# A change to a kernel

A Trainium2 kernel in Tile. Each change is traced through the code before it is run; then its result is given, and at the end why.

## The inputs

From the reference program:

~~~python
kernel_name = 'mk_cond_resid_d1_seqx_r4_d36b50'
def setup_inputs(seed: int=0):
    np.random.seed(seed)
    _w = jnp.asarray
    def _rec_inputs():
        import jax
        import jax.numpy as jnp
        _rk = jax.random.key(seed)
        x = -0.0005207 + 1.001 * jax.random.normal(jax.random.fold_in(_rk, 1), (8, 512, 256), jnp.float32)
        _lenS = 512 - jax.random.randint(jax.random.fold_in(_rk, 7), (8,), 0, max(1, 512 // 4) + 1, jnp.int32)
        _lenS2 = 512 - jax.random.randint(jax.random.fold_in(_rk, 8), (8,), 0, max(1, 512 // 4) + 1, jnp.int32)
        fside_Bx8_0 = jax.random.uniform(jax.random.fold_in(_rk, 11), (8, 8), jnp.float32, 0.0, 0.556406)
        condB_sharedgateprob = jax.random.uniform(jax.random.fold_in(_rk, 12), (8,), jnp.float32, 0.0, 0.794948)
        return (x, fside_Bx8_0, condB_sharedgateprob)
    x, fside_Bx8_0, condB_sharedgateprob = _rec_inputs()
    def _L0_cond_setup():
        import jax, jax.numpy as jnp
        import numpy as np
        E, B, S, D, F = (8, 2, 256, 256, 1024)
        key = jax.random.key(seed)
        ks = jax.random.split(key, 9)
        sc_d = 1.0 / np.sqrt(D)
        sc_f = 1.0 / np.sqrt(F)
        hidden_states = jax.random.normal(ks[0], (B, S, D), dtype=jnp.float32)
        gating_probs = jax.nn.softmax(jax.random.normal(ks[1], (B, E), dtype=jnp.float32), axis=-1)
        shared_gate_prob = jax.nn.sigmoid(jax.random.normal(ks[2], (B, 1), dtype=jnp.float32))
        Wg = jax.random.normal(ks[3], (E, D, F), dtype=jnp.float32) * sc_d
        Wu = jax.random.normal(ks[4], (E, D, F), dtype=jnp.float32) * sc_d
        Wd = jax.random.normal(ks[5], (E, F, D), dtype=jnp.float32) * sc_f
        Sg = jax.random.normal(ks[6], (D, F), dtype=jnp.float32) * sc_d
        Su = jax.random.normal(ks[7], (D, F), dtype=jnp.float32) * sc_d
        Sd = jax.random.normal(ks[8], (F, D), dtype=jnp.float32) * sc_f
        return {'hidden_states': hidden_states, 'gating_probs': gating_probs, 'shared_gate_prob': shared_gate_prob, 'Wg': Wg, 'Wu': Wu, 'Wd': Wd, 'Sg': Sg, 'Su': Su, 'Sd': Sd}
    _L0_cond_all = _L0_cond_setup()
    _L0_cond_in = {k: v for k, v in _L0_cond_all.items() if k in ('Wg', 'Wu', 'Wd', 'Sg', 'Su', 'Sd')}
    del _L0_cond_all
    return {'x': x, 'fside_Bx8_0': fside_Bx8_0, 'condB_sharedgateprob': condB_sharedgateprob, 'L0_cond_Wg': _L0_cond_in['Wg'], 'L0_cond_Wu': _L0_cond_in['Wu'], 'L0_cond_Wd': _L0_cond_in['Wd'], 'L0_cond_Sg': _L0_cond_in['Sg'], 'L0_cond_Su': _L0_cond_in['Su'], 'L0_cond_Sd': _L0_cond_in['Sd']}
~~~

## The kernel

This version passes the check below.

~~~python
from contextlib import ExitStack
import concourse.bass as bass
import concourse.tile as tile
from concourse import mybir
from concourse.bass import ts
from concourse.masks import make_identity
from concourse._compat import with_exitstack
F32 = mybir.dt.float32
AF = mybir.ActivationFunctionType
ALU = mybir.AluOpType
PSUM = bass.MemoryType.PSUM
@with_exitstack
def kernel_body(
    ctx: ExitStack,
    tc: tile.TileContext,
    x: bass.AP,
    gates: bass.AP,
    shared_gate: bass.AP,
    Wg: bass.AP,
    Wu: bass.AP,
    Wd: bass.AP,
    Sg: bass.AP,
    Su: bass.AP,
    Sd: bass.AP,
    out: bass.AP,
):
    nc = tc.nc
    B, S, D = x.shape
    E, _, F = Wg.shape
    P = 128
    HS = S // 2
    NT = S // P
    NE = E + 1
    NR = 4
    NH = B // NR
    C8 = (0.0, 0.5, -0.5, 1.0, -1.0, 2.0, -2.0, 4.0)
    CD = (0.0, 1.0, -1.0, 2.0)
    const = ctx.enter_context(tc.tile_pool(name="const", bufs=1))
    wpool = ctx.enter_context(tc.tile_pool(name="w", bufs=5))
    upool = ctx.enter_context(tc.tile_pool(name="u", bufs=4))
    fpool = ctx.enter_context(tc.tile_pool(name="wf", bufs=4))
    xpool = ctx.enter_context(tc.tile_pool(name="x4", bufs=4))
    vpool = ctx.enter_context(tc.tile_pool(name="v", bufs=3))
    pdpool = ctx.enter_context(tc.tile_pool(name="pd", bufs=4))
    hpool = ctx.enter_context(tc.tile_pool(name="h", bufs=5))
    sumpool = ctx.enter_context(tc.tile_pool(name="sum", bufs=9))
    tpool = ctx.enter_context(tc.tile_pool(name="t", bufs=1))
    apool = ctx.enter_context(tc.tile_pool(name="ap", bufs=1))
    vspool = ctx.enter_context(tc.tile_pool(name="vs", bufs=5))
    spool = ctx.enter_context(tc.tile_pool(name="s", bufs=3))
    dpool = ctx.enter_context(tc.tile_pool(name="d", bufs=5))
    udpool = ctx.enter_context(tc.tile_pool(name="ud", bufs=2))
    iopool = ctx.enter_context(tc.tile_pool(name="io", bufs=2))
    dram = ctx.enter_context(
        tc.tile_pool(name="dram", bufs=1, space=bass.MemoryType.DRAM)
    )
    ps_g = ctx.enter_context(tc.tile_pool(name="ps_g", bufs=3, space=PSUM))
    ps_o = ctx.enter_context(tc.tile_pool(name="ps_o", bufs=1, space=PSUM))
    ps_s = ctx.enter_context(tc.tile_pool(name="ps_s", bufs=1, space=PSUM))
    ident = const.tile([P, P], F32, name="ident")
    make_identity(nc, ident)
    gp = nc.gpsimd
    ve = nc.vector
    paced = [False]
    def behind_in_order(ins, name):
        tc.add_manual_dep(
            ins.ins, name,
            mybir.DependencyInfo(
                mybir.DependencyClass.NoSync, mybir.DependencyReason.DATA
            ),
        )
    def transfer(to, at):
        ins = nc.sync.dma_start(to, at)
        if paced[0]:
            traced = reversed(nc.cur_bb.bb.instructions)
            product = next(i for i in traced if i.engine == mybir.EngineType.PE)
            behind_in_order(ins, product.name)
    def mm(to, w, b, start):
        nc.tensor.matmul(to, w, b, start=start, stop=True, skip_group_check=True)
    def weights(e):
        return (Wg[e], Wu[e], Wd[e]) if e < E else (Sg, Su, Sd)
    coef = const.tile([P, NE, B], F32, name="coef")
    gt = const.tile([P, B, E], F32, name="gt")
    sgt = const.tile([P, B], F32, name="sgt")
    def load_gates():
        transfer(
            gt.rearrange("p b e -> p (b e)"),
            gates.rearrange("b e -> (b e)").partition_broadcast(P),
        )
        transfer(sgt, shared_gate.partition_broadcast(P))
    def make_coef():
        rest = const.tile([P, B], F32, name="rest")
        gp.tensor_scalar(rest, sgt, -1.0, 1.0, ALU.mult, ALU.add)
        for e in range(E):
            gp.tensor_tensor(coef[:, e, :], gt[:, :, e], rest, ALU.mult)
        gp.tensor_copy(coef[:, E, :], sgt)
    def new_po(name):
        return ps_o.tile([P, S], F32, tag="po", name=name)
    def new_stage(name):
        return ps_s.tile([P, S], F32, tag="st", name=name)
    def staged(name, at, c, shape=None):
        st = new_stage(name)
        to = st if shape is None else shape(st)
        if c == 1.0:
            nc.scalar.copy(to, at)
        else:
            nc.scalar.mul(to, at, c)
        return to
    def new_g(m, name):
        return ps_g.tile([P, S], F32, tag=f"g{m}", name=name)
    zero = const.tile([P, P], mybir.dt.bfloat16, name="zero")
    def touch(bank):
        nc.tensor.matmul(
            bank.rearrange("p (t d) -> p t d", t=NT), zero,
            zero.unsqueeze(1).to_broadcast([P, NT, P]), start=True, stop=True,
        )
    def touch_banks():
        banks = [
            pool.tile([P, S], F32, tag=tag, name=f"touch{tag}{k}")
            for pool, tag, n in (
                (ps_g, "g0", 3), (ps_g, "g1", 3), (ps_o, "po", 1)
            )
            for k in range(n)
        ]
        ve.memset(zero, 0.0)
        warm = const.tile([P, 1], F32, name="warm")
        nc.scalar.activation(warm, ident[:, 0:1], AF.Silu)
        for bank in banks:
            touch(bank)
    hub_dram, form_dram = {}, {}
    hub, raw_x = {}, {}
    def dram_tile(name, shape):
        return dram.tile(shape, F32, tag=name, name=name)
    def first_rows(rows):
        for b in range(NR):
            if b % 2 == 0:
                odd = iopool.tile([P, 2, S], F32, tag="io", name=f"xo{b}_0")
            A = apool.tile([P, S], F32, tag=f"accb{b}", name=f"xa{b}_0")
            B = odd[:, b % 2]
            raw_x[b] = A, B
            xv = hub[b] = apool.tile([P, S], F32, tag=f"accB{b}", name=f"xv{b}_0")
            for k in (1, 0):
                pt = (new_po if b % 2 and not k else lambda name: new_g(0, name))(f"ptx{b}_{k}")
                at = pt.rearrange("d (l t h) -> d t h l", l=4, h=32)
                for t in range(NT):
                    nc.tensor.transpose(at[:, t], rows[b][:, t, ts(k, P)], ident)
                nc.scalar.copy(raw_x[b][k], pt)
                if k == 1:
                    continue
                for s in range(2):
                    c = C8[2 * b + s]
                    if c == 0.0:
                        ve.tensor_copy(xv[:, ts(s, HS)], pt[:, ts(s, HS)])
                    else:
                        ve.scalar_tensor_tensor(
                            xv[:, ts(s, HS)], B[:, ts(s, HS)], -c,
                            pt[:, ts(s, HS)], ALU.mult, ALU.add,
                        )
            to = hub_dram[0, b] = dram_tile(f"xd0_{b}", [P, 2, S])
            transfer(to[:, 0], xv)
            transfer(to[:, 1], B)
            yield
    def first_forms():
        for b, b2, k in FORMS_0:
            i, js = (2 * b, (2 * b + 1,)) if b2 == b else (2 * b + k, (2 * b2, 2 * b2 + 1))
            n, name = len(js), f"f{b}{b2}{k}"
            v = vpool.tile([P, n, HS], F32, tag="v", name=f"v{name}")
            vb = xpool.tile([P, 2, n, HS], F32, tag="x4", name=f"vb{name}")
            def staged_x(r):
                st = new_stage(f"x{r}{name}")[:, : n * HS]
                return st.rearrange("p (j s) -> p j s", j=n)
            vi, vj = half(hub[b], i % 2), hub[b2].rearrange("p (j s) -> p j s", j=2)
            st = staged_x(0)
            nc.scalar.copy(st, vi.unsqueeze(1).to_broadcast([P, n, HS]))
            ve.tensor_tensor(v, st, vj[:, 2 - n :], ALU.subtract)
            for r in range(2):
                st = staged_x(1 + r)
                for q, j in enumerate(js):
                    d = C8[i] - C8[j]
                    nc.scalar.mul(
                        st[:, q], half(raw_x[b if r else b2][1], (i if r else j) % 2),
                        -d if r else d,
                    )
                ve.tensor_tensor(vb[:, r], st, v, ALU.subtract if r else ALU.add)
            at = form_dram[0, (b, b2, k)] = dram_tile(f"xf0_{b}{b2}{k}", [P, 3, n, HS])
            transfer(at[:, 0], v)
            transfer(at[:, 1:3], vb)
            yield
    class Unit:
        pass
    units = []
    for h in range(NH):
        for e in range(NE):
            u = Unit()
            u.n, u.h, u.e = len(units), h, e
            u.opens, u.closes = e == 0, e == NE - 1
            u.name = f"{h}_{e}"
            u.WR, u.WD, u.Pt, u.Dt, u.rows, u.cols, u.HB, u.X = ({} for _ in range(8))
            u.UD, u.V, u.S, u.at = {}, {}, {}, {}
            units.append(u)
    def half(t, s):
        return t[:, ts(s, HS)]
    def load_weights(u, b):
        t = u.WR[b] = wpool.tile([P, 2, 2, 2, P], F32, tag="w", name=f"w{u.name}_{b}")
        for m in range(2):
            transfer(
                t[:, m].rearrange("p k j f -> p k (j f)"),
                weights(u.e)[m][:, ts(b, 2 * P)].rearrange("(k p) f -> p k f", p=P),
            )
    def make_at(u, b):
        t = u.WR[b]
        first = 1 if C8[2 * b] == 0.0 else 0
        st = new_stage(f"at{u.name}_{b}").rearrange("p (m j f) -> p m j f", m=2, j=2)
        for j in range(first, 2):
            nc.scalar.mul(st[:, :, j], t[:, :, 0, j], C8[2 * b + j])
        at = t[:, :, 1]
        if u.n == 0 and b < NR - 1:
            at = fpool.tile([P, 2, 2, P], F32, tag="wf", name=f"at{b}_0")
            if first:
                nc.scalar.copy(at[:, :, 0], t[:, :, 1, 0])
        u.at[b] = at
        ve.tensor_tensor(at[:, :, first:], st[:, :, first:], t[:, :, 1, first:], ALU.add)
    def settle_at(u):
        for b in range(NR - 1):
            to = u.WR[b][:, :, 1]
            nc.scalar.copy(to, u.at[b])
            u.at[b] = to
    def load_d(u, b):
        t = u.WD[b] = dpool.tile([P, 2, D], F32, tag="wd", name=f"wd{u.name}_{b}")
        transfer(
            t,
            weights(u.e)[2][2 * b * P : (2 * b + 2) * P].rearrange("(c p) d -> p c d", p=P),
        )
    def make_ad(u, b):
        t = u.WD[b]
        if CD[b] != 0.0:
            st = staged(
                f"ad{u.name}_{b}", t[:, :, :P], CD[b],
                lambda st: st[:, : 2 * P].rearrange("p (c d) -> p c d", c=2),
            )
            ve.tensor_tensor(t[:, :, P:], st, t[:, :, P:], ALU.add)
    def form_d(u, b, b2):
        made = u.UD[b, b2] = udpool.tile(
            [P, 2, 3, P], F32, tag="ud", name=f"ud{u.name}_{b}{b2}"
        )
        U = made[:, :, 0]
        gp.tensor_tensor(U, u.WD[b][:, :, P:], u.WD[b2][:, :, P:], ALU.subtract)
        d = CD[b] - CD[b2]
        if d != 1.0:
            gp.tensor_scalar(U, U, 1.0 / d, 0.0, ALU.mult, ALU.add)
        for r, row in enumerate((b, b2)):
            gp.tensor_tensor(made[:, :, 1 + r], U, u.WD[row][:, :, :P], ALU.subtract)
    accs = [{} for _ in range(NH)]
    def tile_of(h, key):
        accs[h][key] = apool.tile(
            [P, S], F32, tag=f"acc{key[0]}{key[1]}", name=f"acc{key[0]}{key[1]}_{h}"
        )
        return accs[h][key]
    def put(h, key, bank, s):
        acc = accs[h]
        if key not in acc:
            if s == 1.0:
                nc.scalar.copy(tile_of(h, key), bank)
            else:
                nc.scalar.mul(tile_of(h, key), bank, s)
        elif s == 1.0:
            ve.tensor_add(acc[key], bank, acc[key])
        elif s == -1.0:
            ve.tensor_sub(acc[key], acc[key], bank)
        else:
            ve.scalar_tensor_tensor(acc[key], bank, s, acc[key], ALU.mult, ALU.add)
    takes = []
    def taken(ins):
        if takes:
            behind_in_order(ins, takes[-1])
        takes.append(ins.ins.name)
    class Task:
        def __init__(self, u, kind, b, b2=None, k=None):
            self.u, self.kind, self.b, self.b2, self.k = u, kind, b, b2, k
            self.plain = u.n == 0 and (b2 < NR - 1 if kind == "C" else kind == "S" and b < 3)
            self.name = f"{kind}{b}{'' if b2 is None else b2}{'' if k is None else k}_{u.name}"
            self.kept = kind == "H" and (u.n == 0 or u.n == 1 and b < 2)
            self.bank, self.other = {}, {}
            if kind == "C":
                self.i, self.js = 2 * b + k, (2 * b2, 2 * b2 + 1)
                self.key = b, b2, k
            elif kind == "S":
                self.i, self.js = 2 * b, (2 * b + 1,)
                self.key = b, b, 0
            self.w = P * len(self.js) if kind != "H" else 0
        def load(self):
            u = self.u
            if self.kind == "H":
                if not self.kept:
                    t = xpool.tile([P, 2, S], F32, tag="x4", name=f"xv{self.name}")
                    transfer(t, hub_dram[u.h, self.b])
                    self.xv = t[:, 0], t[:, 1]
                return
            if self.plain:
                return
            n = len(self.js)
            self.v = vpool.tile([P, n, HS], F32, tag="v", name=f"v{self.name}")
            self.vb = xpool.tile([P, 2, n, HS], F32, tag="x4", name=f"vb{self.name}")
            at = form_dram[u.h, self.key]
            transfer(self.v, at[:, 0])
            transfer(self.vb, at[:, 1:3])
        def form_u(self):
            u, n = self.u, len(self.js)
            if self.plain:
                return
            at_i = u.at[self.b][:, :, self.i % 2]
            t = self.U = upool.tile([P, 2, n, P], F32, tag="u", name=f"u{self.name}")
            st = new_stage(f"su{self.name}").rearrange("p (q m f) -> p m q f", m=2, q=2)
            for q, j in enumerate(self.js):
                d = C8[self.i] - C8[j]
                if d == 1.0:
                    nc.scalar.copy(st[:, :, q], at_i)
                else:
                    nc.scalar.mul(st[:, :, q], at_i, 1.0 / d)
            for q, j in enumerate(self.js):
                d = C8[self.i] - C8[j]
                at_j = u.at[j // 2][:, :, j % 2]
                ve.scalar_tensor_tensor(
                    t[:, :, q], at_j, -1.0 / d, st[:, :, q], ALU.mult, ALU.add
                )
        def form_w(self, r):
            u, n = self.u, len(self.js)
            if self.plain:
                return
            if n == 1:
                if r == 0:
                    t = self.Ws = fpool.tile([P, 2, 2, P], F32, tag="wf", name=f"w{self.name}")
                    gp.tensor_tensor(
                        t, self.U.to_broadcast([P, 2, 2, P]),
                        u.WR[self.b][:, :, 0], ALU.subtract,
                    )
                    self.W = t[:, :, 0:1], t[:, :, 1:2]
                return
            if r == 0:
                self.W = []
            t = fpool.tile([P, 2, 2, P], F32, tag="wf", name=f"w{self.name}_{r}")
            a_i = u.WR[self.b][:, :, 0, self.i % 2].unsqueeze(2).to_broadcast([P, 2, 2, P])
            gp.tensor_tensor(
                t, self.U, a_i if r == 0 else u.WR[self.b2][:, :, 0], ALU.subtract
            )
            self.W.append(t)
        def seed(self, m):
            if self.kind == "H":
                return
            u = self.u
            if self.kind == "S":
                if m == 0:
                    return
                bank = self.bank[0] = new_g(1, f"b{self.name}")
                if self.plain:
                    return
                p = u.Pt[self.b]
                bank = bank.rearrange("p (m s) -> p m s", m=2)
                nc.scalar.copy(bank, p[:, :, HS:])
                ve.tensor_sub(bank, bank, p[:, :, :HS])
                return
            bank = self.bank[m] = new_g(m, f"b{self.name}_{m}")
            if self.plain:
                return
            nc.scalar.copy(bank, u.Pt[self.b2][:, m])
            pi = u.Pt[self.b][:, m, ts(self.k, HS)]
            bank = bank.rearrange("p (j s) -> p j s", j=2)
            ve.tensor_sub(bank, bank, pi.unsqueeze(1).to_broadcast([P, 2, HS]))
        def alone(self):
            u, b = self.u, self.b
            self.seed(1)
            self.other[0] = new_g(1, f"o{self.name}")
            for k in (1, 0):
                for bank, s in ((self.bank[0], 0), (self.other[0], 1)):
                    for n in range(2):
                        mm(
                            half(bank, n), u.WR[b][:, n, k, 1 - s],
                            half(raw_x[b][k], s), n == 0 and k == 1,
                        )
            for r in range(2):
                self.stage2(1, r)
        def stage1(self, m):
            u = self.u
            if self.kind == "H":
                if self.kept:
                    self.xv = hub[self.b], raw_x[self.b][1]
                t, xv = u.WR[self.b], self.xv
                bank = self.bank[m] = new_g(m, f"b{self.name}_{m}")
                for j in range(2):
                    mm(half(bank, j), t[:, m, 0, j], half(xv[0], j), j == 0)
                if m == 0:
                    u.Pt[self.b] = pdpool.tile([P, 2, S], F32, tag="P", name=f"P{self.name}")
                    u.Dt[self.b] = pdpool.tile([P, 2, S], F32, tag="D", name=f"D{self.name}")
                nc.scalar.copy(u.Pt[self.b][:, m], bank)
            elif self.kind == "S":
                if m:
                    return
                bank = self.bank[0]
                for n in range(2):
                    if self.plain:
                        mm(
                            half(bank, n), u.WR[self.b][:, n, 0, 1],
                            half(raw_x[self.b][0], 0), n == 0,
                        )
                    else:
                        mm(half(bank, n), self.U[:, n, 0], self.v[:, 0], False)
            else:
                bank = self.bank[m]
                for q in range(2):
                    if self.plain:
                        mm(
                            half(bank, q), u.WR[self.b2][:, m, 0, q],
                            half(raw_x[self.b][0], self.k), q == 0,
                        )
                    else:
                        mm(half(bank, q), self.U[:, m, q], self.v[:, q], False)
        def take(self, m):
            if self.kind == "C":
                other = self.other[m] = new_g(m, f"o{self.name}_{m}")
                if not self.plain:
                    taken(ve.tensor_sub(other, self.u.Dt[self.b2][:, m], self.bank[m]))
            elif self.kind == "S" and m and not self.plain:
                bank, other = self.bank[0], self.other[0]
                taken(ve.tensor_sub(
                    other.rearrange("p (m s) -> p m s", m=2),
                    self.u.Dt[self.b][:, :, HS:],
                    bank.rearrange("p (m s) -> p m s", m=2),
                ))
        def silu(self, bank):
            s = spool.tile([P, S], F32, tag="sg", name=f"sg{self.name}_{nc.next_id() if False else len(sgs)}")
            sgs.append(0)
            nc.scalar.activation(s, bank, AF.Silu)
            return s
        def row(self):
            u, b = self.u, self.b
            if b not in u.rows:
                u.rows[b] = sumpool.tile([P, 2, S], F32, tag="sum", name=f"r{b}_{u.name}")
            return u.rows[b]
        def feature(self, to, s, row, bank):
            b = NR * self.u.h + row
            ve.scalar_tensor_tensor(
                to, s, coef[:, self.u.e, b : b + 1], bank, ALU.mult, ALU.mult
            )
        def stage2(self, m, r):
            u, b, b2 = self.u, self.b, self.b2
            if self.kind == "H":
                if r:
                    return
                t, xv, bank = u.WR[b], self.xv, self.bank[m]
                for j in range(2):
                    mm(half(bank, j), u.at[b][:, m, j], half(xv[1], j), False)
                if m == 0:
                    self.sg = self.silu(bank)
                else:
                    R = self.row()
                    diag = R.rearrange("p e (h s) -> p (e h) s", h=2)[:, 0:4:3]
                    self.feature(
                        diag, self.sg.rearrange("p (h s) -> p h s", h=2), b,
                        bank.rearrange("p (h s) -> p h s", h=2),
                    )
                nc.scalar.copy(u.Dt[b][:, m], bank)
            elif self.kind == "S":
                if m == 0:
                    return
                bank = self.other[0] if r == 0 else self.bank[0]
                for n in range(2):
                    if self is tasks[0]:
                        pass
                    elif self.plain:
                        for k in range(r, 2):
                            mm(
                                half(bank, n), u.WR[b][:, n, k, r],
                                half(raw_x[b][k], 1 - r), n == 0 and k == 0,
                            )
                    else:
                        mm(half(bank, n), self.W[r][:, n, 0], self.vb[:, r, 0], False)
                if r == 1 and not self.plain:
                    as2 = bank.rearrange("p (m s) -> p m s", m=2)
                    ve.tensor_add(as2, as2, u.Dt[b][:, :, :HS])
                s = spool.tile([P, S], F32, tag="sg", name=f"sg{self.name}_{r}")[:, :HS]
                nc.scalar.activation(s, half(bank, 0), AF.Silu)
                R = self.row()
                self.feature(half(R[:, r], 1 - r), s, b, half(bank, 1))
            else:
                bank = self.other[m] if r == 0 else self.bank[m]
                if self.plain and r == 0:
                    for k in range(2):
                        mm(bank, u.WR[b][:, m, k, self.k], raw_x[b2][k], k == 0)
                for q in range(2):
                    if not self.plain:
                        mm(half(bank, q), self.W[r][:, m, q], self.vb[:, r, q], False)
                    elif r == 1:
                        mm(
                            half(bank, q), u.WR[b2][:, m, 1, q],
                            half(raw_x[b][1], self.k), False,
                        )
                if r == 1 and not self.plain:
                    as2 = bank.rearrange("p (j s) -> p j s", j=2)
                    ve.tensor_add(
                        as2, as2,
                        u.Dt[b][:, m, ts(self.k, HS)].unsqueeze(1).to_broadcast([P, 2, HS]),
                    )
                if m == 0:
                    s = spool.tile([P, S], F32, tag="sg", name=f"sg{self.name}_{r}")
                    nc.scalar.activation(s, bank, AF.Silu)
                    self.other["s", r] = s
                    return
                s = self.other["s", r]
                for key in ((b, b2), (b2, b)):
                    if key not in u.HB:
                        u.HB[key] = hpool.tile(
                            [P, 2, S], F32, tag="h", name=f"h{key[0]}{key[1]}_{u.name}"
                        )
                if r == 0:
                    self.feature(u.HB[b, b2][:, self.k], s, b2, bank)
                else:
                    self.feature(
                        u.HB[b2, b][:, :, ts(self.k, HS)],
                        s.rearrange("p (j s) -> p j s", j=2), b,
                        bank.rearrange("p (j s) -> p j s", j=2),
                    )
        def finish(self):
            u, b, b2 = self.u, self.b, self.b2
            if self.kind != "C" or self.k == 0:
                return
            if last(u) and (b, b2) in PLAIN:
                return
            t = u.X[b, b2] = tpool.tile([P, 2, S], F32, tag="t", name=f"X{b}{b2}_{u.name}")
            for q in range(2):
                st = new_stage(f"sx{b}{b2}{q}_{u.name}")
                nc.scalar.copy(st, u.HB[b2, b][:, q])
                ve.tensor_sub(t[:, q], st, u.HB[b, b2][:, q])
            for what in (("c", b2, (b, b2)), ("c", b, (b2, b)), ("r", b, (b, b2)), ("r", b2, (b2, b))):
                sums.append((u, *what))
    sgs = []
    sums = []
    def add_sum():
        u, which, n, at = sums.pop(0)
        if which == "r":
            gp.tensor_tensor(u.rows[n], u.rows[n], u.HB[at], ALU.add)
            return
        first = n not in u.cols
        if first:
            u.cols[n] = sumpool.tile([P, 2, S], F32, tag="sum", name=f"c{n}_{u.name}")
        gp.tensor_tensor(
            u.cols[n], u.rows[n] if first else u.cols[n], u.HB[at], ALU.add
        )
    def flush_sums(u, n):
        while any(w is u and k == n for w, _, k, _ in sums):
            add_sum()
    kept = {}
    def keep(u, key):
        kept[u.h, key] = dram_tile(f"kept{u.h}{key[0]}{key[1]}", [P, S])
        transfer(kept[u.h, key], accs[u.h][key])
    def carried_dram(u, name, b, b2):
        key = u.h, (name, b, b2)
        if key not in kept:
            kept[key] = dram_tile(f"k{u.h}{name}{b}{b2}", [P, S])
        return kept[key]
    def load_carried(u, name, b, b2):
        n = f"{name}{b}{b2}_{u.name}"
        if last(u) and name == "R" and b2 == 3:
            t = wpool.tile([P, 2, S], F32, tag="w", name=n)[:, 0]
        elif last(u) and name == "R" and b == 1:
            t = dpool.tile([P, S], F32, tag="wd", name=n)
        else:
            t = vspool.tile([P, S], F32, tag="vs", name=n)
        u.V[name, b, b2] = t
        if not u.opens:
            transfer(t, carried_dram(u, name, b, b2))
    def last(u):
        return u.closes and u.h + 1 == NH
    def closing(u, b, b2):
        return last(u) and (b, b2) not in PLAIN
    def pair(u, b, b2):
        d = CD[b] - CD[b2]
        bank = {}
        def fill(name, added):
            bank[name] = new_po(f"{name}{b}{b2}_{u.name}")
            bank["clear", name] = u.opens or (added and not closing(u, b, b2))
            if not bank["clear", name]:
                nc.scalar.copy(bank[name], u.V[name, b, b2])
        def products(name, form, at):
            o, t = bank[name], u.V[name, b, b2]
            for n in range(2):
                mm(o, u.UD[b, b2][:, n, form], at()[:, n], bank["clear", name] and n == 0)
            if not closing(u, b, b2):
                if bank["clear", name] and not u.opens:
                    ve.tensor_add(t, o, t)
                else:
                    nc.scalar.copy(t, o)
                transfer(carried_dram(u, name, b, b2), t)
            elif name == "R":
                put(u.h, ("B", b2), o, d)
                nc.scalar.copy(t, o)
            elif name == "S":
                put(u.h, ("B", b), o, -d)
                ve.tensor_sub(u.V["R", b, b2], u.V["R", b, b2], o)
            else:
                ve.tensor_add(o, o, u.V["R", b, b2])
                put(u.h, ("b", b), o, 1.0)
                put(u.h, ("b", b2), o, -1.0)
        groups = (
            ("R", 1, lambda: u.HB[b, b2]), ("S", 2, lambda: u.HB[b2, b]),
            ("T", 0, lambda: u.X[b, b2]),
        )
        return [
            (lambda added, n=n: fill(n, added), lambda n=n, f=f, at=at: products(n, f, at))
            for n, f, at in groups
        ]
    def row_sums(u, b):
        acc, bank = accs[u.h], {}
        def fill(added, key):
            if key[0] == "b":
                flush_sums(u, b)
            other = last(u) and added and b != 1
            bank[key] = (new_stage if other else new_po)(f"{key[0]}{b}_{u.name}")
            bank["add"] = added and key in acc
            bank["full"] = key in acc and not added
            if bank["full"]:
                nc.scalar.copy(bank[key], acc[key])
        def products(key):
            po, at, from_ = bank[key], (u.rows, u.cols)[key[0] == "B"][b], P * (key[0] == "B")
            for n in range(2):
                mm(
                    po, u.WD[b][:, n, from_ : from_ + P], at[:, n],
                    not bank["full"] and n == 0,
                )
            if bank["add"]:
                ve.tensor_add(acc[key], po, acc[key])
            else:
                nc.scalar.copy(acc[key] if bank["full"] else tile_of(u.h, key), po)
            if u.closes and not last(u):
                keep(u, key)
        return [
            (lambda added, key=key: fill(added, key), lambda key=key: products(key))
            for key in (("b", b), ("B", b))
        ]
    def squares(a, b, q):
        return a[b].rearrange("s (k q d) -> q s k d", k=2, d=32)[q]
    def load_turned(to, b):
        at = x[b].rearrange("(c r t) d -> r t c d", r=32, t=NT)
        for k in (1, 0):
            for q in range(4):
                transfer(
                    to[:, k].rearrange("p (t c d) -> p t c d", t=NT, d=32)[ts(q, 32)],
                    at[:, :, :, ts(4 * k + q, 32)],
                )
                if q % 2:
                    yield
    def io_tile(name):
        return iopool.tile([P, 2, S], F32, tag="io", name=name)
    def prepare(h):
        for b in range(NR):
            to = hub_dram[h, b] = dram_tile(f"xd{h}_{b}", [P, 2, S])
            rows, both = io_tile(f"xin{b}_{h}"), io_tile(f"xt{b}_{h}")
            yield from load_turned(rows, NR * h + b)
            yield
            yield
            for k in (1, 0):
                ve.transpose(both[:, k], rows[:, k])
                yield
            first = 1 if C8[2 * b] == 0.0 else 0
            st = new_stage(f"sp{b}_{h}")
            for s in range(first, 2):
                nc.scalar.mul(st[:, ts(s, HS)], both[:, 1, ts(s, HS)], -C8[2 * b + s])
            at = slice(first * HS, S)
            ve.tensor_tensor(both[:, 0, at], st[:, at], both[:, 0, at], ALU.add)
            yield
            yield
            transfer(to, both)
            yield
        for b in range(NR):
            t = io_tile(f"sf{b}_{h}")
            transfer(t, hub_dram[h, b])
            yield
            yield
            d = C8[2 * b] - C8[2 * b + 1]
            v = t[:, 0, 0:HS]
            gp.tensor_tensor(v, v, t[:, 0, HS:], ALU.subtract)
            nc.scalar.mul(t[:, 1, HS:], t[:, 1, HS:], d)
            nc.scalar.mul(t[:, 1, :HS], t[:, 1, :HS], -d)
            yield
            gp.tensor_tensor(t[:, 1, HS:], t[:, 1, HS:], v, ALU.add)
            gp.tensor_tensor(t[:, 1, :HS], t[:, 1, :HS], v, ALU.subtract)
            yield
            to = form_dram[h, (b, b, 0)] = dram_tile(f"xf{h}_{b}{b}0", [P, 3, 1, HS])
            for n, at in enumerate((v, t[:, 1, HS:], t[:, 1, :HS])):
                transfer(to[:, n, 0], at)
            yield
        for b, b2 in PAIRS:
            for k in range(2):
                i, js = 2 * b + k, (2 * b2, 2 * b2 + 1)
                ti, tj = io_tile(f"fi{b}{b2}{k}_{h}"), io_tile(f"fj{b}{b2}{k}_{h}")
                transfer(tj, hub_dram[h, b2])
                yield
                for n in range(2):
                    transfer(
                        ti[:, :, ts(n, HS)], hub_dram[h, b][:, :, ts(k, HS)]
                    )
                yield
                yield
                v = ti[:, 0]
                gp.tensor_tensor(v, v, tj[:, 0], ALU.subtract)
                yield
                yield
                for r, t in enumerate((tj, ti)):
                    st = new_stage(f"f{r}{b}{b2}{k}_{h}")
                    for q, j in enumerate(js):
                        d = C8[i] - C8[j]
                        nc.scalar.mul(half(st, q), half(t[:, 1], q), -d if r else d)
                    ve.tensor_tensor(t[:, 1], st, v, ALU.subtract if r else ALU.add)
                    yield
                to = form_dram[h, (b, b2, k)] = dram_tile(f"xf{h}_{b}{b2}{k}", [P, 3, 2, HS])
                for n, at in enumerate((v, tj[:, 1], ti[:, 1])):
                    transfer(to[:, n], at.rearrange("p (j s) -> p j s", j=2))
                yield
    def close_rows(h):
        for i in range(NR):
            y = io_tile(f"y{i}_{h}")
            for r in range(2):
                transfer(y[:, r], kept[h, ("bB"[r], i)])
            yield
            for b, b2 in PAIRS:
                if i not in (b, b2):
                    continue
                s, d = 1.0 if i == b else -1.0, CD[b] - CD[b2]
                vs = io_tile(f"vs{i}_{b}{b2}_{h}")
                transfer(vs[:, 0], kept[h, ("T", b, b2)])
                transfer(vs[:, 1], kept[h, ("S", b, b2)])
                yield
                yield
                st = staged(f"c0{i}_{b}{b2}_{h}", vs[:, 1], 1.0)
                ve.tensor_sub(vs[:, 0], vs[:, 0], st)
                yield
                if i == b:
                    st = staged(f"c1{i}_{b}{b2}_{h}", vs[:, 1], -d)
                    ve.tensor_add(y[:, 1], st, y[:, 1])
                    yield
                transfer(vs[:, 1], kept[h, ("R", b, b2)])
                yield
                yield
                st = staged(f"c2{i}_{b}{b2}_{h}", vs[:, 1], 1.0)
                ve.tensor_add(vs[:, 0], st, vs[:, 0])
                yield
                if i == b2:
                    st = staged(f"c3{i}_{b}{b2}_{h}", vs[:, 1], d)
                    ve.tensor_add(y[:, 1], st, y[:, 1])
                    yield
                st = staged(f"c4{i}_{b}{b2}_{h}", vs[:, 0], s)
                ve.tensor_add(y[:, 0], st, y[:, 0])
                yield
            if CD[i] != 0.0:
                st = staged(f"c5{i}_{h}", y[:, 0], -CD[i])
                ve.tensor_add(y[:, 1], st, y[:, 1])
                yield
            t = io_tile(f"to{i}_{h}")
            for r in range(2):
                ve.transpose(t[:, r], y[:, r])
                yield
            xr = y.rearrange("p a (c d) -> p (a c) d", d=32).rearrange(
                "p (c k) d -> p c k d", k=2
            )
            for q in range(4):
                transfer(xr[ts(q, 32)], squares(x, NR * h + i, q))
                yield
            yield
            for r in range(2):
                gp.tensor_tensor(
                    xr[:, :, r], t[:, r].rearrange("p (c d) -> p c d", d=32), xr[:, :, r],
                    ALU.add,
                )
                yield
            for q in range(4):
                transfer(squares(out, NR * h + i, q), xr[ts(q, 32)])
                if q % 2:
                    yield
    def close_pairs(h):
        acc = accs[h]
        for b, b2 in PLAIN:
            d = CD[b] - CD[b2]
            t, u = io_tile(f"cp{b}{b2}_{h}"), io_tile(f"cq{b}{b2}_{h}")
            for at, name in ((t[:, 0], "R"), (t[:, 1], "S"), (u[:, 0], "T")):
                transfer(at, kept[h, (name, b, b2)])
            yield
            yield
            for row, at, s in ((b2, t[:, 0], d), (b, t[:, 1], -d)):
                if abs(s) != 1.0:
                    gp.tensor_scalar(u[:, 1], at, abs(s), 0.0, ALU.mult, ALU.add)
                    at = u[:, 1]
                gp.tensor_tensor(
                    acc["B", row], acc["B", row], at, ALU.add if s > 0 else ALU.subtract
                )
                yield
            gp.tensor_tensor(u[:, 0], u[:, 0], t[:, 1], ALU.subtract)
            gp.tensor_tensor(u[:, 0], u[:, 0], t[:, 0], ALU.add)
            yield
            gp.tensor_tensor(acc["b", b], acc["b", b], u[:, 0], ALU.add)
            gp.tensor_tensor(acc["b", b2], acc["b", b2], u[:, 0], ALU.subtract)
            yield
    backs, raws = {}, {}
    def load_back(b):
        t = backs[b] = pdpool.tile([P, NT, D], F32, tag="P", name=f"back{b}")
        transfer(t, x[NR * (NH - 1) + b].rearrange("(p t) d -> p t d", t=NT))
    def load_raw(u, bs):
        t = iopool.tile([P, 2, 2, D], F32, tag="io", name=f"raw{bs[0]}")
        for n, b in enumerate(bs):
            raws[b] = t[:, n]
            transfer(
                t[:, n],
                weights(u.e)[2][2 * b * P : (2 * b + 2) * P].rearrange(
                    "(c p) d -> p c d", p=P
                ),
            )
    def row_bank(b, c, t):
        return new_g((c + t) % 2, f"row{b}_{c}{t}").rearrange("p (t d) -> p t d", t=2)
    def add_plain(u, rows, b, c, i, ts_, first):
        for t in ts_:
            for n in range(2):
                nc.tensor.matmul(
                    rows[:, t], u.HB[i, b][:, n, ts(2 * c + t, P)], raws[i][:, n],
                    start=first and t == ts_[0] and n == 0, stop=True, skip_group_check=True,
                )
    def turn_back(b, rows, c, ts_, first):
        acc, back = accs[-1], backs[b]
        if CD[b] != 0.0 and c == 0:
            put(NH - 1, ("B", b), acc["b", b], -CD[b])
        for t in ts_:
            for r in range(2):
                nc.tensor.matmul(
                    rows[:, t, ts(r, P)], acc["bB"[r], b][:, ts(2 * c + t, P)], ident,
                    start=first and t == ts_[0] and r == 0, stop=True, is_transpose=True,
                    skip_group_check=True,
                )
        at = out[NR * (NH - 1) + b].rearrange("(p t) d -> p t d", t=NT)
        these, of = slice(2 * c + ts_[0], 2 * c + ts_[-1] + 1), slice(ts_[0], ts_[-1] + 1)
        ve.tensor_add(back[:, these], rows[:, of], back[:, these])
        transfer(at[:, these], back[:, these])
    PAIRS = ((0, 1), (0, 2), (1, 2), (0, 3), (1, 3), (2, 3))
    PLAIN = ((1, 3), (2, 3))
    FORMS_0 = (
        (0, 3, 0), (0, 3, 1), (3, 3, 0), (1, 3, 0), (1, 3, 1), (2, 3, 0), (2, 3, 1), (0, 0, 0),
        (0, 1, 0), (0, 1, 1), (0, 2, 0), (0, 2, 1), (1, 1, 0), (1, 2, 0), (1, 2, 1), (2, 2, 0),
    )
    FORM_STEPS = (*range(3, 14), 15, 17, 18, 20, 22)
    def unit_tasks(u, nxt):
        for what in "01a H2 01b S2 02a 02b 12a H3 12b S3 03a 03b +H0 13a +S0 13b +H1 23a +S1 23b".split():
            at = u
            if what[0] == "+":
                at, what = nxt, what[1:]
                if at is None:
                    continue
            if what[0] in "HS":
                yield Task(at, what[0], int(what[1]))
            else:
                yield Task(at, "C", int(what[0]), int(what[1]), "ab".index(what[2]))
    tasks = [Task(units[0], k, b) for k, b in (("S", 0), ("H", 0), ("S", 1), ("H", 1))]
    for u in units:
        nxt = units[u.n + 1] if u.n + 1 < len(units) else None
        tasks += unit_tasks(u, nxt)
    place = {t.name: n for n, t in enumerate(tasks)}
    LOAD, FORM = 2, 2
    before, form_at = {}, {}
    def at_step(n, what):
        before.setdefault(max(n, 0), []).append(what)
    for n, t in enumerate(tasks):
        u = t.u
        if t.kind == "H":
            if u.n or t.b > 2:
                at_step(n - 6, lambda u=u, t=t: load_weights(u, t.b))
            at_step(n - 3 if n > 3 else n, lambda u=u, t=t: make_at(u, t.b))
        at_step(n - LOAD, t.load)
        if t.kind != "H":
            form_at.setdefault(max(n - FORM, 0), []).append(t.form_u)
            at_step(n, lambda t=t: t.form_w(0))
            at_step(n, lambda t=t: t.form_w(1))
    at_step(place[f"C121_{units[0].name}"] + 2, lambda: settle_at(units[0]))
    DOWN = {
        4: "01", 5: "01", 6: "01", 8: "02", 9: "02", 10: "02 12", 11: "12", 12: "12",
        13: "03 03", 14: "03+", 15: "r0 r0", 17: "13 13", 18: "13+", 19: "r1 r1",
        21: "23", 22: "23 23", 23: "r2+", 24: "r2", 27: "r3", 28: "r3",
    }
    LAST = {
        4: "01", 5: "01", 6: "01", 7: "02", 8: "02", 9: ". 02", 10: ". 12", 11: "12", 12: "12", 13: "03 r1", 14: "03 r1", 15: "03 r2", 16: "r2 r0", 17: "r0 r3", 18: "r3",
    }
    FORM_D = {(0, 1): 2, (0, 2): 6, (1, 2): 8, (0, 3): 11, (1, 3): 15, (2, 3): 18}
    LOAD_D = (-5, -2, 2, 6)
    down_at = {}
    for u in units:
        base = place[f"C010_{u.name}"]
        streams = {}
        for what in ("r0", "r1", "r2", "r3", "01", "02", "12", "03", "13", "23"):
            streams[what] = (
                row_sums(u, int(what[1])) if what[0] == "r"
                else pair(u, int(what[0]), int(what[1]))
            )
        for n, groups in (LAST if last(u) else DOWN).items():
            for w in groups.split():
                if w == ".":
                    down_at.setdefault(base + n, []).append(
                        (False, lambda added: None, lambda: None)
                    )
                    continue
                added, w = w[-1] == "+", w.strip("+")
                down_at.setdefault(base + n, []).append((added, *streams[w].pop(0)))
                if w[0] != "r":
                    name = "TSR"[len(streams[w])]
                    at_step(
                        base + n - 2,
                        lambda u=u, name=name, w=w: load_carried(u, name, int(w[0]), int(w[1])),
                    )
        for (b, b2), n in FORM_D.items():
            if not (last(u) and (b, b2) in PLAIN):
                at_step(base + n, lambda u=u, b=b, b2=b2: form_d(u, b, b2))
        for b, n in enumerate(LOAD_D):
            at_step(base + n, lambda u=u, b=b: load_d(u, b))
            at_step(base + n + 2, lambda u=u, b=b: make_ad(u, b))
        if last(u):
            at_step(base + 13, lambda u=u: load_raw(u, (3, 1)))
            at_step(base + 14, lambda u=u: load_raw(u, (2,)))
            for b, n in enumerate((11, 13, 15, 15)):
                at_step(base + n, lambda b=b: load_back(b))
    HAND = {mybir.EngineType.PE, mybir.EngineType.Pool}
    by_hand = ExitStack()
    by_hand.enter_context(tc.manual_schedule(engines=HAND))
    at_start = ExitStack()
    at_start.enter_context(
        tc.manual_schedule(engines=HAND | {mybir.EngineType.DVE, mybir.EngineType.Activation})
    )
    touch_banks()
    rows = []
    for b in range(NR):
        t = hpool.tile([P, NT, D], F32, tag="h", name=f"xin{b}")
        transfer(t, x[b].rearrange("(p t) d -> p t d", t=NT))
        rows.append(t)
        if b < 3:
            load_weights(units[0], b)
        if b == 0:
            load_gates()
    first = first_rows(rows)
    next(first)
    make_coef()
    beginning = place[f"C010_{units[NE].name}"]
    ending = place[f"C010_{units[-1].name}"]
    aside = [first_forms(), prepare(1), close_rows(0), close_pairs(NH - 1)]
    for n in range(max(max(down_at), len(tasks)) + 1):
        nxt = tasks[n] if n < len(tasks) else None
        cur = tasks[n - 1] if 0 < n <= len(tasks) else None
        u = (cur or nxt or tasks[-1]).u
        for what in before.pop(n, ()):
            what()
        if n in (2, 3):
            next(first)
        if n == 2:
            at_start.close()
        if n == 0:
            nxt.alone()
            next(first)
            continue
        if n == 1:
            cur = None
        if n == 4:
            paced[0] = True
        ahead = tasks[n + 1] if n + 1 < len(tasks) else None
        groups = down_at.get(n, [])
        if len(groups) > 2:
            raise ValueError(n)
        if groups:
            groups[0][1](groups[0][0])
        same = cur and cur.kind == "S"
        for m in range(2):
            def group():
                for _, _, products in groups[m : m + 1]:
                    products()
                    for _, fill, _ in groups[m + 1 :]:
                        fill(True)
            if same and not m:
                group()
            if nxt:
                nxt.stage1(m)
            if same and m:
                group()
            if cur:
                cur.stage2(m, 0)
            if not same:
                group()
            if m and nxt and nxt.kind == "S":
                nxt.other[0] = new_g(1, f"o{nxt.name}")
            if ahead:
                ahead.seed(m)
            if cur:
                cur.stage2(m, 1)
            if nxt:
                nxt.take(m)
            if m == 0:
                for form in form_at.pop(n, ()):
                    form()
            if sums:
                add_sum()
            if m and cur:
                cur.finish()
            if m and n in FORM_STEPS:
                next(aside[0])
            elif m and n > FORM_STEPS[-1] and not beginning <= n < beginning + 9:
                k = 1 if n < beginning else 2 if n < ending else 3
                next(aside[k], None)
        if n == ending - 1:
            for _ in aside[2]:
                pass
        if u.closes and u.h + 1 < NH and cur and cur.name.startswith("C23"):
            for _ in aside[1]:
                pass
    u = units[-1]
    plain = {
        b: [i for i in range(NR) if (min(i, b), max(i, b)) in PLAIN] for b in range(NR)
    }
    for b in range(NR):
        for c in range(2):
            for t in ((0,), (1,)) if b == NR - 1 and c else ((0, 1),):
                rows = row_bank(b, c, t[0])
                for n, i in enumerate(plain[b]):
                    add_plain(u, rows, b, c, i, t, n == 0)
                turn_back(b, rows, c, t, not plain[b])
    by_hand.close()
_INS = [
    "x",
    "fside_Bx8_0",
    "condB_sharedgateprob",
    "L0_cond_Wg",
    "L0_cond_Wu",
    "L0_cond_Wd",
    "L0_cond_Sg",
    "L0_cond_Su",
    "L0_cond_Sd",
]
_OUTS = [((8, 512, 256), "float32")]
def kernel(**inputs):
    import numpy as _np
    import concourse.bacc as _bacc
    import concourse.tile as _tile
    from concourse import mybir as _mybir
    from concourse.bass_utils import run_bass_kernel_spmd as _run
    nc = _bacc.Bacc("TRN2", target_bir_lowering=False, num_devices=1)
    arrays, args = {}, []
    for name in _INS:
        a = _np.ascontiguousarray(inputs[name])
        arrays[f"in_{name}_dram"] = a
        args.append(nc.dram_tensor(f"in_{name}_dram", a.shape, _mybir.dt.from_np(a.dtype), kind="ExternalInput").ap())
    for i, (shape, dtype) in enumerate(_OUTS):
        dt = _mybir.dt.from_np(_np.dtype(dtype))
        args.append(nc.dram_tensor(f"out_{i}_dram", shape, dt, kind="ExternalOutput").ap())
    with _tile.TileContext(nc) as tc:
        kernel_body(tc, *args)
    r = _run(nc, [arrays], core_ids=[0])
    got = tuple(r.results[0][f"out_{i}_dram"] for i in range(len(_OUTS)))
    return got[0]
~~~

## The check

Each version is built for the chip and then run in the instruction-level simulator with its race detector on. The run must end, and the outputs must be finite and agree with the reference within bounds. A version can fail by a data race, a semaphore race, a deadlock, NaN or inf, wrong values, a read of memory that it has not written, or a refusal by the build. The simulator fills memory that was never written with NaN and refuses most reads of bytes that still belong to an earlier tile. Tile gives a tile its slot at its first write; tiles of one tag take their slots in the order in which the code first writes them, while other ready work may be reordered; a deadlock over slots is found when the kernel is built.

## Change 1, to the kernel above

~~~diff
--- before.py
+++ after.py
@@ -920,7 +920,7 @@
             at_step(base + 14, lambda u=u: load_raw(u, (2,)))
             for b, n in enumerate((11, 13, 15, 15)):
                 at_step(base + n, lambda b=b: load_back(b))
-    HAND = {mybir.EngineType.PE, mybir.EngineType.Pool}
+    HAND = {mybir.EngineType.PE, mybir.EngineType.Pool, mybir.EngineType.Activation}
     by_hand = ExitStack()
     by_hand.enter_context(tc.manual_schedule(engines=HAND))
     at_start = ExitStack()
~~~

### Trace

1. The single hunk adds `mybir.EngineType.Activation` to `HAND`. `by_hand` therefore keeps ScalarE, as well as PE and Pool, in written order until `by_hand.close()`. `at_start` already included ScalarE, so its set is unchanged. No tile, tag, shape or operand changes. ScalarE instructions share tags `st` (PSUM, bufs 1), `po` (PSUM, bufs 1), `g0`/`g1` (3), `sg` (3), `P`/`D` (4), and others.

2. Are data dependencies reversed? Every ScalarE read follows its producer in the code, so data alone adds no cycle. What remains is slots: a ScalarE instruction may wait for a release whose cause is written later and passes through ScalarE again.

3. `g0`/`g1`: can `ahead.seed(m)` need a fourth bank? When it runs, `cur.other[m]` has been read in `stage2(m, 0)`, leaving `cur.bank`, `nxt.bank` and the new bank: three. For an S task, `nxt.other[0] = new_g(...)` is called before the seed, but it is first written in `take` or later. Three slots suffice.

4. `P`/`D`, bufs 4, with offsets from C01a of a unit: 0 01a, 1 H2, 2 01b, 3 S2, 4 02a, 5 02b, 6 12a, 7 H3, 8 12b, 9 S3, 10 03a, 11 03b, 12 H0 of the next unit. The new Pt0 is written at step 12 and the old one is last read by the seed of 03b at step 10. The new Dt0 is written at step 13 and the old one is last read at step 12. Both are released in time. `sg` tiles die inside their own step.

5. `wf`, bufs 4, in unit 0: three `at` tiles live until `settle_at` at step 10, and S3 takes the fourth slot. `form_w` of 03a is written just before `settle_at`, so Pool waits for ScalarE copies. Those copies need only earlier work, apart from whatever stands in front of them on ScalarE; step 6 looks there.

6. Tag `t`, bufs 1, written in `finish`. X02 is written at step 6 (cur = 02b). `DOWN` gives pair 02 the steps 8, 9 and 10, hence R, S, T; `("T", 0, lambda: u.X[b, b2])` reads X02 at step 10. X12 is written in `finish` when cur = 12b, offset 8, hence at step 9 with m = 1. Its first write therefore stands before the last read of X02, and it must wait for the T02 products on PE at step 10.

7. What does that wait hold? The loop of `finish` is: `st = new_stage(...)`, `nc.scalar.copy(st, u.HB[b2, b][:, q])`, `ve.tensor_sub(t[:, q], st, ...)`. For q = 0, ScalarE fills the only `st` slot; the VectorE subtract, the first write of X12, waits for the `t` slot. For q = 1, the ScalarE copy waits for the `st` slot, which only the q = 0 subtract releases. With ScalarE in written order, everything written after the q = 1 copy waits too.

8. Do the T02 products need such a later ScalarE instruction? At step 10 `groups[0][1](groups[0][0])` calls `fill` with added False. In unit 0, `u.opens` makes `clear` True and no copy is emitted. cur is S3, so `same` places `group()` before `stage1(0)` and `stage2`; the T02 products do not need the blocked settle copies, and unit 0 gets through here.

9. Unit 1 (h 0, e 1): `u.opens` is False and added is False, so `clear` is False and `nc.scalar.copy(bank[name], u.V[name, b, b2])` is emitted. It comes after the q = 1 copy. The T02 matmuls have start False on that bank and need its contents. The circle is: T fill copy behind q = 1 copy; q = 1 copy needs `st` from q = 0 subtract; subtract needs slot `t`; slot `t` needs X02 released by the T02 matmuls; those matmuls need the fill copy.

10. Why is this circle open before the change? ScalarE could then take the T fill ahead of the q = 1 copy: the fill uses `po`, whose S02 contents were drained at step 9, and no `st`. After the change that reordering is forbidden.

11. Of the remaining tags, briefly: for rows 0, 1 and 2 the `acc` tags replace hub and raw rows from absolute steps 19, 23 and 27, after their last form reads at 15, 20 and 22. `io` tiles are used in sequence. Neither precedes the circle with another fault.

12. The slot circle in unit 1 depends on no timing, only on written ScalarE order, on the data dependencies of step 9 and on the single slots of `t` and `st`. The forecast is a deadlock, found while the schedule is built, before any value is computed.

Verdict before the run: it deadlocks (chance of passing: 4 in 100).

### Result

The version deadlocked.

~~~text
DeadlockException: Deadlock detected!
Tile sx121_0_1_2006 (needed by I-2007, InstTensorCopy from kernel.py::531) is waiting for a slot of tag 'st' of pool 'ps_s' (bufs=1); all of that tag's slots are held by sx120_0_1_2003.
Tile X12_0_1_2002 (needed by I-2005, InstTensorTensor from kernel.py::532) is waiting for a slot of tag 't' of pool 't' (bufs=1); all of that tag's slots are held by X02_0_1_1831.
Tile wC031_0_1_1_2066 (needed by I-2067, InstTensorTensor from kernel.py::343) is waiting for a slot of tag 'wf' of pool 'wf' (bufs=4); all of that tag's slots are held by wC030_0_1_0_2010, wC030_0_1_1_2012, wC031_0_1_0_2064, wS3_0_1_1953.
If the tiles on a line above must be live at the same time, raise bufs= for their tag or give some of them another tag.
  line 1052, in kernel: with _tile.TileContext(nc) as tc:
~~~

## Trying a fix

Steps 6, 7 and 9 hold: sx121_0_1 waits for sx120_0_1's `st` slot, X12_0_1 for X02_0_1's `t` slot; the wC031_0_1_1 wait follows. The T02 products must be written before X12; a second 4 KiB `t` slot would overfill SBUF.

~~~diff
--- before.py
+++ after.py
@@ -877,5 +877,5 @@
     at_step(place[f"C121_{units[0].name}"] + 2, lambda: settle_at(units[0]))
     DOWN = {
-        4: "01", 5: "01", 6: "01", 8: "02", 9: "02", 10: "02 12", 11: "12", 12: "12",
+        4: "01", 5: "01", 6: "01", 8: "02", 9: "02 02", 10: ". 12", 11: "12", 12: "12",
         13: "03 03", 14: "03+", 15: "r0 r0", 17: "13 13", 18: "13+", 19: "r1 r1",
         21: "23", 22: "23 23", 23: "r2+", 24: "r2", 27: "r3", 28: "r3",
~~~

T02 now runs at step 9 with m = 1, ahead of `finish`, so X02 is released by work written before X12. The placeholder leaves R12 where it was. Other pairs already finish T before the next X, also under `LAST`. T02 now adds into its carried tile, loaded one step earlier; five `vs` slots allow it, and only rounding moves. The main risk is another ScalarE slot circle in later units that the first one hid. Chance of passing: 77 in 100.

The patched version passed the check.

The patched version passed, so the forecast held and no further circle stopped the build; it was not run on a chip. The patch cures the fault for the check and keeps `Activation` in `HAND`. After the first unit of each half, outside the last unit, T02 gives up its ScalarE fill for a VectorE add. "must be written before X12" is too strong: writing only the T02 fill ahead of the q = 1 copy would also open this circle.

## Why change 1 failed

The rule comes from the code and the message: a slot wait closes a circle when its release needs an instruction written later on the same engine, once that engine keeps written order. Before the change nothing in the written order protected these lines. ScalarE was free to take the T02 fill, whose `po` bank was already drained, ahead of the q = 1 copy.

On a chip. The build stops while the instructions are being ordered, so no program exists and nothing reaches a chip.

The trace in hindsight. The forecast was right. Step 9, resting on steps 6 and 7, decided it. The message shows the two slot waits; it does not name the T02 fill, which is read from the code and borne out by the patch that passed. The result settles step 8: unit 0 does get past this point, because every tile named belongs to unit 0_1. The patched version passes with ScalarE still in written order, which fits that the T02 fill standing behind the q = 1 copy of X12 on ScalarE was what mattered. The remark on `io` tiles in step 11 was asserted rather than traced. The message's `wf` line was not forecast; step 5 looked at that tag only in unit 0.

To carry over. When one more engine is put under `manual_schedule`, walk its written order past each instruction that may wait for a slot, whatever the tag's `bufs`, and check whether that slot's release needs, directly or through waits on other engines, an instruction written later on the same engine. Do it for a unit with `u.opens` False too, since the fill copy that closes the circle is emitted only there.
